# A change to a kernel

A Trainium2 kernel in raw Bass. Each change is traced through the code before it is run; then its result is given, and at the end why.

## The inputs

From the reference program:

~~~python
kernel_name = 'mk_vit_tower_d2_tok_img256_r4_e4b103'
~~~

The reference program's inputs, by name, type and shape:

~~~text
x: float32 [4, 3, 224, 224]
L0_tok_ln1_g: float32 [192]
L0_tok_ln1_b: float32 [192]
L0_tok_W1: float32 [192, 64]
L0_tok_b1: float32 [64]
L0_tok_ln2_g: float32 [64]
L0_tok_ln2_b: float32 [64]
L0_tok_Wp1: float32 [64, 64]
L0_tok_bp1: float32 [64]
L0_tok_lnp_g: float32 [64]
L0_tok_lnp_b: float32 [64]
L0_tok_Wp2: float32 [64, 64]
L0_tok_bp2: float32 [64]
L0_attn_wq: float32 [64, 64]
L0_attn_wk: float32 [64, 64]
L0_attn_wv: float32 [64, 64]
L0_attn_wa: float32 [64, 128]
L0_attn_wg: float32 [64, 64]
L0_attn_wo: float32 [64, 64]
L0_attn_gn_weight: float32 [64]
L0_attn_gn_bias: float32 [64]
L0_attn_bias: float32 [64]
L0_ffn_sW1: float32 [64, 64]
L0_ffn_sb1: float32 [64]
L0_ffn_sW2: float32 [64, 128]
L0_ffn_sb2: float32 [128]
L0_ffn_sW3: float32 [128, 64]
L0_ffn_sb3: float32 [64]
L0_ffn_eW1: float32 [4, 64, 128]
L0_ffn_eb1: float32 [4, 128]
L0_ffn_eW2: float32 [4, 128, 64]
L0_ffn_eb2: float32 [4, 64]
L0_ffn_eW3: float32 [4, 64, 64]
L0_ffn_eb3: float32 [4, 64]
L0_ffn_gW: float32 [64, 4]
L0_ffn_gb: float32 [4]
L1_attn_Q: float32 [8, 32, 64]
L1_attn_K: float32 [8, 32, 64]
L1_attn_VO: float32 [8, 64, 64]
L1_ffn_router_w: float32 [8, 64]
L1_ffn_w1: float32 [8, 64, 64]
L1_ffn_b1: float32 [8, 64]
L1_ffn_w2: float32 [8, 64, 64]
L1_ffn_b2: float32 [8, 64]
~~~

## The kernel

This version passes the check below. Parts that the changes do not touch are left out, as marked.

~~~python
from contextlib import ExitStack
import numpy as np
import concourse.bass as bass
from concourse import mybir
from concourse.alu_op_type import AluOpType as ALU
F32 = mybir.dt.float32
F32R = mybir.dt.float32r
ACT = mybir.ActivationFunctionType
AX = mybir.AxisListType
B, C, IMG, PS = 4, 3, 224, 8
NP = IMG // PS
TOK = NP * NP
HALF = TOK // 2
HCOL = NP // 2
D = 64
FEAT = C * PS * PS
KF = FEAT // 2
REP = 3
# ... lines 19 to 21 left out
HEADS, R = 8, 32
# ... lines 23 to 28 left out
GT = 98
NGT = HALF // GT
NQ = 2 * NGT
HROWS = 98
OJ, OC = 2, HCOL // 2
GROUPS = 7
class Tally:
# ... lines 36 to 40 left out
    def now(self):
        return self.reg + self.n
# ... lines 43 to 45 left out
    before = {t: t.n for t in per}
# ... lines 47 to 63 left out
TABLE_B = [("ident", 128), ("center", 128), ("mean", 128), ("router", R), ("mw1", PAIRS * 128),
# ... lines 65 to 74 left out
def build(nc, x, table_a, table_b, out):
    ctx = ExitStack()
    with ctx:
        def sem(name):
            return ctx.enter_context(nc.semaphore(name))
# ... lines 80 to 82 left out
        H = sb(ctx, "H", [128, B, HALF])
# ... lines 84 to 136 left out
        zi = sb(reg2, "zi", [GT, NQ])
        part = sb(reg2, "part", [GT, 3, NQ * D])
        acc = sb(reg2, "acc", [GT, 2, NQ * D])
        OUT = sb(reg2, "OUT", [GT, 2 * B, NQ * D])
# ... lines 141 to 158 left out
        P = ctx.enter_context(nc.psum_tensor("P", [128, 8, 512], F32))
        def bank(n, w=HALF):
            return P[:, n, 0:w]
        def A(name, rows=128):
            lo, hi = COLS_A[name]
            return wa[0:rows, lo:hi]
        def Bt(name, rows=128):
            lo, hi = COLS_B[name]
            return wb[0:rows, lo:hi]
        def col(name, n=0, rows=128):
            lo = COLS_A[name][0] + n
            return wa[0:rows, lo:lo + 1]
        def square_buf(S):
            return sqm if S == 5 else sq
        def rstd_buf(S):
            return rsm if S == 5 else rs
        TOK2, POOL3, GATE, MOE0, ATT, MOE1 = range(6)
        pixels_in, wa_in, wb_in = sem("pixels_in"), sem("wa_in"), sem("wb_in")
        xf_in = [sem(f"xf_in{b}") for b in range(B)]
        vec_step, act_step = sem("vec_step"), sem("act_step")
        split0, split1, high_done, w0_split, w1_split = sem("split0"), sem("split1"), sem("high_done"), sem("w0_split"), sem("w1_split")
        w1_full, w1_ready, wp1_full, wp1_ready = sem("w1_full"), sem("w1_ready"), sem("wp1_full"), sem("wp1_ready")
        eps_set, woy_ready, sel0_ready, sel1_ready = sem("eps_set"), sem("woy_ready"), sem("sel0_ready"), sem("sel1_ready")
        stats_ready, sd_ready, xn_ready = sem("stats_ready"), sem("sd_ready"), sem("xn_ready")
        turned, xT_ready, patch_full, t0_done = sem("turned"), sem("xT_ready"), sem("patch_full"), sem("t0_done")
        vo_full, vb_ready = sem("vo_full"), sem("vb_ready")
        squared_vec = sem("squared_vec")
        centred, squared, var_full, rstd_ready, normed = (sem("centred"), sem("squared"), sem("var_full"),
                                                          sem("rstd_ready"), sem("normed"))
        main_full, silu_ready, h0_ready = sem("main_full"), sem("silu_ready"), sem("h0_ready")
        h_ready = sem("h_ready")
        rows_cleared = sem("rows_cleared")
        logits_out, logits_turned = sem("logits_out"), sem("logits_turned")
        logits_full, expo_in, expo_out, gates_ready = (sem("logits_full"), sem("expo_in"), sem("expo_out"),
                                                       sem("gates_ready"))
        hid_full, hid_done = sem("hid_full"), sem("hid_done")
        wbc_full, wbc_done, moe_full = sem("wbc_full"), sem("wbc_done"), sem("moe_full")
        qk_full, qk_hi, qk_lo = sem("qk_full"), sem("qk_hi"), sem("qk_lo")
        xv_full, xv_done, slots_set = sem("xv_full"), sem("xv_done"), sem("slots_set")
        slot_in = [sem(f"slot_in{s}") for s in range(4)]
        value_in = [sem(f"value_in{s}") for s in range(4)]
        mrow_in = [sem(f"mrow_in{s}") for s in range(4)]
        rows_out = sem("rows_out")
        max_full, max_done, mhl_ready = sem("max_full"), sem("max_done"), sem("mhl_ready")
        turn_full, turn_done = sem("turn_full"), sem("turn_done")
        st_full, exp_done, av_done, ctx_done = sem("st_full"), sem("exp_done"), sem("av_done"), sem("ctx_done")
        proj_full, proj_done, block_done = sem("proj_full"), sem("proj_done"), sem("block_done")
        sums, grouped, summed, join_full = sem("sums"), sem("grouped"), sem("summed"), sem("join_full")
        stored = [sem(f"stored{b}") for b in range(B)]
# ... lines 208 to 213 stand in the diff
            for b in range(B + 1):
                if b >= 1:
                    for p in range(E0 // 2):
                        for h in range(2):
                            index["l2", b - 1, p, h] = n
                            n += 1
                    for h in range(2):
                        index["s2", b - 1, h] = n
                        n += 1
                    index["wT", b - 1] = n
                    n += 1
                if b < B:
                    index["s1", b] = n
                    n += 1
                    for e in range(E0):
                        for h in range(2):
                            index["l1", b, e, h] = n
                            n += 1
            base = n
            order = [("g1", c, p, h) for c in range(3) for p in range(PAIRS) for h in range(2)]
            order += [("wT1", b) for b in range(B)] + [("g1", 3, p, h) for p in range(PAIRS) for h in range(2)]
            order += [("out", b, part) for b in range(B) for part in range(2)]
            for n, key in enumerate(order):
                index[key] = base + n
            return index, base
        HID, HID1 = hid_index()
        def ring(k):
# ... lines 241 to 243 left out
        def wait_centred(engine, S, b):
            if S == TOK2:
                engine.wait_ge(t0_done, GROUPS)
            elif S == POOL3:
                engine.wait_ge(main_full, b + 1)
            else:
                engine.wait_ge(centred, 4 * (S - GATE) + b + 1)
        def bias_of(S):
            return biasc[:, S - POOL3:S - POOL3 + 1] if S in (POOL3, GATE, MOE0) else None
        def rows_bank(S, b):
            return bank(4 + b if S == MOE0 else b)
        def var_bank(S, b):
            return bank(b if S == MOE0 else 4 + b)
        @block.sync
        def _(sync):
# ... lines 259 to 264 left out
            for b in range(B):
                sync.wait_ge(normed, 4 * ATT + b + 1)
# ... lines 267 to 269 left out
            def fill_stacks(i, s):
                rows = slice(s * R, (s + 1) * R)
                for dst, src in ((Qs[0:R, s, :], QKH[rows, 0, i, :]), (Qs[R:2 * R, s, :], QKH[rows, 0, i, :]),
                                 (Qs[2 * R:3 * R, s, :], QKL[rows, 0, i, :]),
                                 (Ks[0:R, s, :], QKH[rows, 1, i, :]), (Ks[R:2 * R, s, :], QKL[rows, 1, i, :]),
                                 (Ks[2 * R:3 * R, s, :], QKH[rows, 1, i, :])):
# ... lines 276 to 311 left out
            rows = out.rearrange("b (k i h j cd) d -> b i k h j (cd d)", k=REP, i=NP, h=2, j=OJ)
            for b in range(B):
                sync.wait_ge(hid_done, HID["out", b, 1] + 1)
                for j in range(OJ):
                    for k in range(REP):
                        sync.dma_start(rows[b, :, k, :, j, :], OT[j * NP:(j + 1) * NP, b, :, :]).then_inc(stored[b], 16)
# ... lines 318 to 320 left out
        def _(scalar):
            scalar.dma_start(wa[:, 0:EARLY_A], table_a[:, 0:EARLY_A]).then_inc(wa_in, 16)
            steps = Tally()
# ... lines 324 to 330 left out
                                         bias=col("ln1_b", k, KF), scale=col("ln1_g", k, KF)).then_inc(xT_ready, 1)
            def tokens_out(g, p):
                scalar.wait_ge(patch_full, g + 1)
                nc.scalar.activation(
                    state.rearrange("p b (j i) -> p b j i", i=NP)[:, :, bass.ds(2 * g, 2), :].rearrange("p b j i -> p j b i"),
                    P[:, 4 + p, 0:2 * T].rearrange("p (j b i) -> p j b i", j=2, b=B), ACT.Identity,
                    bias=b1c[:, :]).then_inc(t0_done, 1)
            scalar.wait_ge(eps_set, 1)
            scalar.wait_ge(wa_in, 16)
            scalar.wait_ge(w1_ready, 1)
            deviations(0, 0)
            deviations(1, 1)
            turned_patches(0, 0)
            def cycle(g, p):
                deviations(g + 1, 1 - p)
                turned_patches(g, p)
                tokens_out(g - 1, 1 - p)
            def two(i):
                cycle(2 * i + 1, 1)
                cycle(2 * i + 2, 0)
            repeat(scalar, 0, 2, {}, two)
            cycle(5, 1)
            turned_patches(6, 0)
            tokens_out(5, 1)
            tokens_out(6, 0)
            def norm(S):
                for b in range(2):
# ... lines 358 to 379 stand in the diff
                    scalar.wait_ge(normed, 4 * S + b + 1)
                    for h in range(2):
                        nc.scalar.activation(xs[0:D, b, h * HALF:(h + 1) * HALF], xhat[h * D:(h + 1) * D, b, :], ACT.Copy)\
                          .then_inc(high_done, 1)
            high_parts(MOE0, xs0)
            def exponents(gate, n):
                src, dst = (gate.dif, gate.ex) if n == 0 else (gate.d21, gate.e21)
                nc.scalar.activation(dst, src, ACT.Exp).then_inc(expo_out, 1)
            def hidden(key, dst, func, bias=None, rows=128, width=HALF):
                k = HID[key]
                scalar.wait_ge(hid_full, k + 1)
                nc.scalar.activation(dst, P[0:rows, ring(k)[0], 0:width], func, **({} if bias is None else dict(bias=bias)))\
                  .then_inc(hid_done, 1)
            for b in range(B + 1):
                if b >= 1:
                    c = b - 1
                    if c >= 1:
                        scalar.wait_ge(moe_full, c)
                    if c == 0:
                        scalar.wait_ge(expo_in, 2)
                        exponents(gate0, 1)
                    for p in range(E0 // 2):
                        for h in range(2):
                            hidden(("l2", c, p, h), h2[:, p, h, :], ACT.Relu, col("eb2", p))
                    for h in range(2):
                        hidden(("s2", c, h), s2[:, h, :], ACT.Relu, col("sb2"))
                    hidden(("wT", c), wT0[:, :], ACT.Copy, rows=96)
# ... lines 407 to 416 left out
            norm(ATT)
            for b in range(B):
                for k in range(8):
                    qk, group, h = k // 4, k // 2 % 2, k % 2
                    scalar.wait_ge(qk_full, 8 * b + k + 1)
                    nc.scalar.activation(QKH[:, qk, 2 * b + group, h * HALF:(h + 1) * HALF], bank(4 + k % 4), ACT.Copy)\
# ... lines 423 to 433 left out
            def context_out(n, first):
# ... lines 435 to 437 left out
                nc.scalar.activation(CT[:, :], bank(6), ACT.Copy).then_inc(ctx_done, 1)
# ... lines 439 to 447 left out
            def group_out(i):
                scalar.wait_ge(sums, 3 * i + 3)
                nc.scalar.activation(OUT[:, i, :], acc[:, 0, :], ACT.Copy).then_inc(grouped, 1)
# ... lines 451 to 453 left out
            norm(MOE1)
            high_parts(MOE1, xs1)
# ... lines 456 to 464 left out
            def gelus(b):
                for p in range(PAIRS):
                    for h in range(2):
                        hidden(("g1", b, p, h), g1[:, b, p, h, :], ACT.Gelu, Bt("mb1")[:, p:p + 1])
            for b in range(3):
                gelus(b)
            for b in range(B):
                hidden(("wT1", b), wT1[:, b, :], ACT.Copy, rows=96)
# ... lines 473 to 477 left out
        def _(pool):
            def heads(i, first=False, final=False):
                for s, (dst, a, b_) in enumerate(((acc[:, 0, :], part[:, 0, :], part[:, 1, :]),
# ... lines 481 to 487 left out
                    nc.gpsimd.tensor_tensor(dst, a, b_, ALU.add).then_inc(sums, 1)
# ... lines 489 to 494 left out
        def _(pe):
            def mm(dst, lhsT, rhs, start=True, stop=True, **more):
                return nc.tensor.matmul(dst, lhsT, rhs, start=start, stop=stop, **more)
            pe.wait_ge(wa_in, 16)
            w1_t = A("w1_t", D)
            for k in range(2):
                mm(P[0:KF, 7, k * D:(k + 1) * D], w1_t[:, k * KF:(k + 1) * KF], A("c64", D))
            for h in range(2):
                last = mm(P[h * D:(h + 1) * D, 7, FEAT:FEAT + 1], A("c64", D), A("b1", D))
            last.then_inc(w1_full, 1)
            def turn(g, p):
                pe.wait_ge(xn_ready, g + 1)
                for q in range(4):
                    for k in range(2):
                        last = nc.tensor.transpose(P[0:KF, 2 * p + k, q * T:(q + 1) * T], xn[:, p, q, k * KF:(k + 1) * KF],
                                                   A("ident", T)[:, 0:T])
                last.then_inc(turned, 1)
            def project(g, p):
                pe.wait_ge(xT_ready, 2 * g + 2)
                for k in range(2):
                    for h in range(2):
                        last = mm(P[h * D:(h + 1) * D, 4 + p, 0:2 * T], w1c[:, k, :], xT[:, p, k, 2 * T * h:2 * T * (h + 1)],
                                  k == 0, k == 1)
                last.then_inc(patch_full, 1)
            turn(0, 0)
            pe.wait_ge(w1_ready, 1)
            def two(i):
                turn(2 * i + 1, 1)
                project(2 * i, 0)
                turn(2 * i + 2, 0)
# ... lines 525 to 541 stand in the diff
            last.then_inc(vo_full, 1)
            mm(P[:, 1, 0:128], A("wp1_t"), Bt("center"))
            mm(P[:, 2, 0:128], A("wp2_t"), Bt("center"))
            mm(P[:, 2, 128:256], A("wo_t"), Bt("center"))
            for n, name in enumerate(("bp1", "bp2", "abias")):
                last = mm(P[:, 1, 128 + n:129 + n], Bt("center"), col(name))
            last.then_inc(wp1_full, 1)
            norm(TOK2)
# ... lines 550 to 563 stand in the diff
            for b in range(B):
                pe.wait_ge(normed, 4 * GATE + b + 1)
                mm(bank(b), A("wg"), xhat[:, b, :]).then_inc(main_full, 1)
# ... lines 567 to 576 stand in the diff
            def logits(weights, gate, S):
                for b in range(B):
                    pe.wait_ge(normed, 4 * S + b + 1)
                    last = mm(P[b * R:(b + 1) * R, 4, 0:HALF], weights, xhat[:, b, :])
                last.then_inc(logits_full, 1)
                pe.wait_ge(logits_out, 1 + (S == MOE1))
                for ct in range(NGT):
                    last = nc.tensor.transpose(P[0:GT, 4, ct * 128:(ct + 1) * 128], gate.lt[:, ct * GT:(ct + 1) * GT], Bt("ident"))
                last.then_inc(logits_turned, 1)
            def bank_of(key, first):
                k = HID[key]
                n, size = ring(k)
                if k - size >= first:
                    pe.wait_ge(hid_done, k - size + 1)
                elif k < size:
                    pe.wait_ge(h_ready, k + 1)
                return n
            def gate_rows(key, wsp, b, first):
                n = bank_of(key, first)
                for ct in range(NGT):
                    last = nc.tensor.transpose(P[0:96, n, ct * GT:(ct + 1) * GT], wsp[:, ct * B + b, :].bitcast(F32),
                                               Bt("ident", GT)[:, 0:GT])
                last.then_inc(hid_full, 1)
            ew2 = A("ew2").rearrange("p (e n) -> p e n", e=E0)
            ew3 = A("ew3").rearrange("p (e n) -> p e n", e=E0 // 2)
            sw2 = A("sw2").rearrange("p (h n) -> p h n", h=2)
            def first_layer(b):
                mm(bank(bank_of(("s1", b), 0)), A("sw1"), xhat[:, b, :]).then_inc(hid_full, 1)
# ... lines 605 to 607 left out
                for e in range(E0):
                    for h in range(2):
                        n = bank_of(("l1", b, e, h), 0)
                        for part in range(2):
                            last = mm(bank(n), ew1r[:, part, e, :], xs0[:, b, h * HALF:(h + 1) * HALF], part == 0, part == 1)
                        last.then_inc(hid_full, 1)
            def broadcast_gate(sel, rows, n):
# ... lines 615 to 617 left out
                mm(bank(banks[(n - first) % len(banks)]), sel, rows).then_inc(wbc_full, 1)
            logits(A("gw"), gate0, MOE0)
            first_layer(0)
            for b in range(B):
                for p in range(E0 // 2):
                    pe.wait_ge(hid_done, HID["l1", b, 2 * p + 1, 1] + 1)
                    for h in range(2):
                        n = bank_of(("l2", b, p, h), 0)
                        for e in range(2):
                            last = mm(P[e * D:(e + 1) * D, n, 0:HALF], ew2[:, 2 * p + e, :], h1[:, 2 * p + e, h, :])
                        last.then_inc(hid_full, 1)
                pe.wait_ge(hid_done, HID["s1", b] + 1)
                for h in range(2):
                    mm(bank(bank_of(("s2", b, h), 0)), sw2[:, h, :], s1[:, :]).then_inc(hid_full, 1)
                if b == 0:
                    pe.wait_ge(gates_ready, 1)
                gate_rows(("wT", b), gate0.wsp, b, 0)
                if b + 1 < B:
                    first_layer(b + 1)
                pe.wait_ge(hid_done, HID["wT", b] + 1)
                if b == 0:
                    pe.wait_ge(sel0_ready, 1)
                for m in range(2):
                    broadcast_gate(sel0r[:, 0, m, :], wT0[:, :], E0 * b + m)
                if b >= 1:
                    pe.wait_ge(h_ready, B + b)
                for part in range(2):
                    mm(bank(7), eb3r[:, part, :], wT0[:, :], part == 0, False, skip_group_check=True)
                for h in range(2):
                    mm(P[h * D:(h + 1) * D, 7, 0:HALF], A("sw3"), s2[:, h, :], False, False, skip_group_check=True)
                for m in range(E0):
                    if m + 2 < E0:
                        broadcast_gate(sel0r[:, 1, m, :], wT0[:, :], E0 * b + m + 2)
                    pe.wait_ge(wbc_done, E0 * b + m + 1)
                    h = m % 2
# ... lines 653 to 659 stand in the diff
                for k in range(8):
                    if 8 * b + k >= 4:
                        pe.wait_ge(qk_lo, 8 * b + k - 3)
                    mm(bank(4 + k % 4), qk[:, k // 4, k // 2 % 2, k % 2, :], xhat[:, b, :]).then_inc(qk_full, 1)
                pe.wait_ge(xf_in[b], 32)
                for t in range(NT):
                    last = nc.tensor.transpose(P[0:T, b, t * D:(t + 1) * D], XF[:, b, t * T:(t + 1) * T],
                                               A("ident", D)[:, 0:D])
                last.then_inc(xv_full, 1)
            pe.wait_ge(xv_done, B)
            pe.wait_ge(qk_lo, 8 * B)
            def max_tile(i, s, t, c, lead=None):
                if t == 0 and c == 0:
                    pe.wait_ge(slot_in[s], 96 * (i + 1))
                if lead is None:
                    pe.wait_ge(max_done, 14 * (4 * i + s) + 2 * t + c - 1)
                    n = c
                else:
                    n = LEAD_BANKS[lead % 3]
                    if lead >= 3:
                        pe.wait_ge(max_done, lead - 2)
                mm(P[0:T, n, 0:HALF], Qs[0:96, s, t * T:(t + 1) * T], Ks[0:96, s, c * HALF:(c + 1) * HALF]).then_inc(max_full, 1)
            def max_turn(i, s):
                pe.wait_ge(mhl_ready, 4 * i + s + 1)
                nc.tensor.transpose(P[0:2 * NT, 7, 0:T], mhl[:, :].bitcast(F32), Bt("ident", T)[:, 0:T]).then_inc(turn_full, 1)
            def score_tile(i, s, u, p, first):
                k = 7 * (4 * i + s) + u
                if u == 0:
                    pe.wait_ge(mrow_in[s], 16 * (i + 1))
                if not first:
                    pe.wait_ge(exp_done, k - 1)
                for c in range(2):
                    last = mm(P[0:T, 2 + 2 * p + c, 0:HALF], Ks[:, s, u * T:(u + 1) * T], Qs[:, s, c * HALF:(c + 1) * HALF])
                last.then_inc(st_full, 1)
            def context_tile(i, s, u, p, first):
# ... lines 695 to 700 left out
                for h in range(2):
                    last = mm(P[h * D:(h + 1) * D, 6, 0:HALF], XVs[:, s, u * D:(u + 1) * D], PT[:, p, h * HALF:(h + 1) * HALF],
                              u == 0, u == NT - 1, skip_group_check=True)
                last.then_inc(av_done, 1)
            def head_out(i, s, first, bank1_used):
# ... lines 706 to 712 left out
                for k in range(NGT):
                    tokens = CT[:, k * GT:(k + 1) * GT]
                    if k < NGT - 1:
                        mm(P[0:GT, 7, 2 * k * W:2 * (k + 1) * W], tokens, VBs[:, s, :])
                mm(P[0:GT, 7, 6 * W:7 * W], tokens, VBs[:, s, 0:W])
                pe.wait_ge(max_done, bank1_used)
                mm(P[0:GT, 1, HALF:HALF + W], tokens, VBs[:, s, W:2 * W]).then_inc(proj_full, 1)
# ... lines 720 to 728 left out
                            max_tile(*tile, 0)
                        if u == TURN and not (final and s == 3):
                            if not (first and s < 2):
                                pe.wait_ge(proj_done, 4 * i + s - 1)
                            max_turn(i + (s == 3), (s + 1) % 4)
                        if not (first and step == 0):
                            before = step - 1
                            context_tile(i if before >= 0 else i - 1, before // 7 % 4, before % 7, before % 2,
                                         first and before < 7)
                        if u == 2 and not (first and s == 0):
                            used = 14 * (4 * tile[0] + tile[1]) + 2 * tile[2] if more else 14 * NH
                            head_out(i if s else i - 1, (s - 1) % 4, first and s == 1, used)
                        if more:
                            if u == 3 and not (first and s == 0):
                                pe.wait_ge(block_done, 4 * i + s)
                            max_tile(*tile, 1)
            for j in range(LEAD):
                if j == 8:
                    max_turn(0, 0)
                for c in range(2):
                    max_tile(0, j // 7, j % 7, c, 2 * j + c)
            four_heads(0, first=True)
            repeat(pe, 1, 7, {}, four_heads)
            four_heads(7, final=True)
            context_tile(7, 3, 6, 1, False)
            head_out(7, 3, False, 14 * NH)
            for b in range(B):
                pe.wait_ge(summed, b + 1)
                for k in range(NGT):
                    for h in range(2):
# ... lines 759 to 765 stand in the diff
                    pe.wait_ge(h_ready, 3 * B + b + 1)
                n = bank_of(("out", b, part), HID1)
                c0, c1 = OUT_PARTS[part]
                for c in range(c0, c1):
                    w = OJ * NP
                    last = nc.tensor.transpose(P[0:w, n, (c - c0) * 128:(c - c0 + 1) * 128], Y[:, b, c * w:(c + 1) * w], Bt("ident"))
                last.then_inc(hid_full, 1)
            def hidden_layer(b):
                pe.wait_ge(split1, 2 * b + 2)
                for p in range(PAIRS):
                    for h in range(2):
                        n = bank_of(("g1", b, p, h), HID1)
                        for part in range(2):
                            last = mm(bank(n), mw1r[:, part, p, :], xs1[:, b, h * HALF:(h + 1) * HALF], part == 0, part == 1)
                        last.then_inc(hid_full, 1)
            AHEAD = 2
            def gate_of(m):
                if m < B * E1:
                    if m % E1 == 0:
                        pe.wait_ge(hid_done, HID["wT1", m // E1] + 1)
                    broadcast_gate(sel1r[:, m // 2 % PAIRS, m % 2, :], wT1[:, m // E1, :], B * E0 + m)
            mw2 = Bt("mw2").rearrange("p (e n) -> p e n", e=PAIRS)
            pe.wait_ge(w1_split, 1)
            for b in range(3):
                hidden_layer(b)
            pe.wait_ge(gates_ready, 2)
            pe.wait_ge(sel1_ready, 1)
# ... lines 793 to 796 left out
            for b in range(B):
                sums = MOE1_BANKS[b % 2]
                if b >= 2:
                    pe.wait_ge(h_ready, 3 * B + b - 1)
                for part in range(2):
                    mm(bank(sums), mb2r[:, part, :], wT1[:, b, :], part == 0, False, skip_group_check=True)
                for e in range(2 * PAIRS):
# ... lines 804 to 808 left out
                    last = mm(P[h * D:(h + 1) * D, sums, 0:HALF], mw2[:, e // 2, :], g1[:, b, e // 2, h, :], False,
# ... lines 810 to 816 left out
        def _(vector):
            steps = Tally()
            def own():
                vector.wait_ge(vec_step, steps.now())
            nc.vector.memset(eps[:, :], EPS).then_inc(eps_set, 1)
            nc.vector.memset(VB[:, :, :], 0.0).then_inc(vec_step, steps.one())
# ... lines 823 to 825 left out
            def stats(g, p):
                for q in range(4):
                    nc.vector.bn_stats(bst[:, p, q, :], pixels(g, q)).then_inc(vec_step, steps.one())
# ... lines 829 to 832 left out
            def apply(g, p):
                vector.wait_ge(sd_ready, g + 1)
                nc.vector.reciprocal(ri[:, p, :], sd[:, p, :]).then_inc(vec_step, steps.one())
# ... lines 836 to 857 left out
            repeat(vector, 0, 2, {steps: 10}, two)
            cycle(5, 1)
            apply(6, 0)
            def split_weights(hi, lo, w):
                nc.vector.tensor_copy(hi, w).then_inc(vec_step, steps.one())
                own()
                return nc.vector.tensor_tensor(lo, w, hi.bitcast(F32), ALU.subtract)
            def norm(S, between=None):
                for b in range(2, B):
                    wait_centred(vector, S, b)
                    rows = state[:, b, :] if S == TOK2 else xhat[:, b, :]
                    if S != TOK2:
                        if bias_of(S) is not None:
                            nc.vector.tensor_scalar(rows, rows_bank(S, b), bias_of(S), None, ALU.add).then_inc(vec_step, steps.one())
                        else:
                            nc.vector.tensor_copy(rows, rows_bank(S, b)).then_inc(vec_step, steps.one())
                        own()
                    nc.vector.tensor_tensor(square_buf(S)[:, b, :], rows, rows, ALU.mult).then_inc(squared_vec, 1)
                if between is not None:
                    between()
                for b in range(B):
                    vector.wait_ge(rstd_ready, 4 * S + b + 1)
                    rstd = rstd_buf(S)[:, b, :]
                    if bias_of(S) is not None:
                        ins = nc.vector.scalar_tensor_tensor(xhat[:, b, :], rows_bank(S, b), bias_of(S), rstd, ALU.add, ALU.mult)
                    else:
                        ins = nc.vector.tensor_tensor(xhat[:, b, :], state[:, b, :] if S == TOK2 else rows_bank(S, b), rstd,
                                                      ALU.mult)
                    if S == TOK2:
                        ins.then_inc(vec_step, steps.one())
                        own()
                        ins = nc.vector.tensor_scalar(xhat[:, b, :], xhat[:, b, :], col("ln2_g"), col("ln2_b"), ALU.mult, ALU.add)
                    ins.then_inc(normed, 1)
            def first_operands():
# ... lines 892 to 903 left out
                nc.vector.tensor_scalar(ycol[:, :], col("gn_w"), 0.0, col("gn_b"), ALU.mult, ALU.add).then_inc(vec_step, steps.one())
# ... lines 905 to 909 left out
                nc.vector.memset(gate0.wsp[:, :, :].bitcast(F32), 0.0).then_inc(vec_step, steps.one())
                split_weights(eb3r[:, 0, :], eb3r[:, 1, :], A("eb3", 96))
                split_weights(ew1r[:, 0, :, :], ew1r[:, 1, :, :], A("ew1").rearrange("p (e n) -> p e n", e=E0)).then_inc(w0_split, 1)
            norm(TOK2, first_operands)
            norm(POOL3)
            def tokenizer_out():
                for b in range(B):
                    vector.wait_ge(main_full, B + b + 1)
                    nc.vector.tensor_scalar(H[:, b, :], bank(4 + b), col("bp2"), None, ALU.add).then_inc(h0_ready, 1)
            norm(GATE, tokenizer_out)
            norm(MOE0)
            def tt(o, a, b_, op):
                nc.vector.tensor_tensor(o, a, b_, op).then_inc(vec_step, steps.one())
                own()
            def reduce(o, a, op):
                nc.vector.tensor_reduce(o, a, AX.X, op).then_inc(vec_step, steps.one())
                own()
            def low_part(xs, split, b):
                for h in range(2):
                    vector.wait_ge(high_done, (8 if xs is xs1 else 0) + 2 * b + h + 1)
# ... lines 930 to 932 left out
            def copy_logits(gate, n):
                vector.wait_ge(logits_full, n)
                nc.vector.tensor_copy(gate.lt[:, :], bank(4)).then_inc(logits_out, 1)
            def gating(gate, E, bias, idx, pair_softmax, asked, meanwhile):
                N = B * NGT * 2
                wide = [GT, N, E]
# ... lines 939 to 941 left out
                lg = P[0:GT, 4, 0:N // 2 * R].rearrange("p (n x) -> p n x", x=R)[:, :, 0:2 * E]
                if bias is None:
                    nc.vector.tensor_copy(gate.a.rearrange("p (n h) e -> p n (h e)", h=2), lg).then_inc(vec_step, steps.one())
                    own()
                else:
                    tt(gate.a.rearrange("p (n h) e -> p n (h e)", h=2), lg, bias.unsqueeze(1).broadcast_to([GT, N // 2, 2 * E]), ALU.add)
# ... lines 948 to 951 left out
                reduce(gate.m[:, :], gate.ex, ALU.add)
                nc.vector.reciprocal(gate.m[:, :], gate.m[:, :]).then_inc(vec_step, steps.one())
# ... lines 954 to 958 left out
                for r, s in zip(best, chosen):
# ... lines 960 to 964 left out
                    if r is best[0]:
                        nc.vector.scalar_tensor_tensor(gate.a[:, :, :], s, -2.0, probs, ALU.mult, ALU.add)\
                          .then_inc(vec_step, steps.one())
                        own()
                        probs = gate.a[:, :, :]
                if pair_softmax:
# ... lines 971 to 973 left out
                    nc.vector.tensor_scalar(gate.m[:, :], gate.e21, 1.0, None, ALU.add).then_inc(vec_step, steps.one())
                    own()
                    nc.vector.reciprocal(gate.v1[:, :], gate.m[:, :]).then_inc(vec_step, steps.one())
                    own()
                    tt(gate.v2[:, :], gate.e21, gate.v1[:, :], ALU.mult)
                else:
                    tt(gate.m[:, :], gate.v1[:, :], gate.v2[:, :], ALU.add)
                    nc.vector.tensor_scalar(gate.m[:, :], gate.m[:, :], 1e-12, None, ALU.max).then_inc(vec_step, steps.one())
                    own()
                    nc.vector.reciprocal(gate.m[:, :], gate.m[:, :]).then_inc(vec_step, steps.one())
# ... lines 984 to 988 left out
                tt(gate.p[:, :, :], gate.s1[:, :, :], gate.s2[:, :, :], ALU.add)
                w = gate.p.rearrange("p (n h) e -> p n (h e)", h=2)
                if gate is gate1:
                    vector.wait_ge(rows_cleared, 1)
                hi, lo = gate.wsp[:, :, 0:2 * E], gate.wsp[:, :, 32:32 + 2 * E]
                nc.vector.tensor_copy(hi, w).then_inc(vec_step, steps.one())
# ... lines 995 to 998 left out
            for b in range(B):
                vector.wait_ge(main_full, 3 * B + b + 1)
                nc.vector.scalar_tensor_tensor(H[:, b, :], bank(b), col("abias"), H[:, b, :], ALU.add, ALU.add)\
                  .then_inc(h_ready, 1)
            gating(gate0, E0, A("gb", GT), A("idx0", GT), True, {"logits": 1, "exp": 1},
                   lambda n: low_part(xs0, split0, n + 1))
            low_part(xs0, split0, 3)
            def times_gate(n, buf):
                vector.wait_ge(wbc_full, n + 1)
                first, banks = wbc_banks(n)
                nc.vector.tensor_tensor(buf, bank(banks[(n - first) % len(banks)]), buf, ALU.mult).then_inc(wbc_done, 1)
            for b in range(B):
# ... lines 1011 to 1013 left out
                nc.vector.scalar_tensor_tensor(H[:, b, :], bank(7), col("sb3"), H[:, b, :], ALU.add, ALU.add)\
                  .then_inc(h_ready, 1)
            norm(ATT)
            for n in range(8 * B):
# ... lines 1018 to 1020 left out
                nc.vector.tensor_tensor(QKL[cols], bank(4 + k % 4), QKH[cols].bitcast(F32), ALU.subtract).then_inc(qk_lo, 1)
            vector.wait_ge(xv_done, B)
            nc.vector.memset(Ks[96:98, :, :].bitcast(F32), 1.0).then_inc(slots_set, 1)
            def row_max(i, s, t, c, n=None):
                vector.wait_ge(max_full, 14 * (4 * i + s) + 2 * t + c + 1)
                nc.vector.tensor_reduce(mx[:, s % 2, c, t:t + 1], bank(c if n is None else n)[0:T, :], AX.X, ALU.max)\
                  .then_inc(max_done, 1)
            def minus_max(i, s, part_):
                if part_ == 0:
                    vector.wait_ge(max_done, 14 * (4 * i + s) + 14)
                    nc.vector.tensor_tensor(mxf[:, :], mx[:, s % 2, 0, :], mx[:, s % 2, 1, :], ALU.max).then_inc(vec_step, steps.one())
                elif part_ == 1:
                    own()
                    nc.vector.tensor_scalar(mhl[:, 0:NT], mxf[:, :], -1.0, None, ALU.mult).then_inc(vec_step, steps.one())
# ... lines 1035 to 1041 left out
            def divide_block(i, s, tile, first=False):
                if tile is None:
# ... lines 1044 to 1046 left out
                nc.vector.reciprocal(zi[:, NQ - 1:NQ], P[0:GT, 1, HALF + D:HALF + D + 1]).then_inc(vec_step, steps.one())
# ... lines 1048 to 1052 left out
                nc.vector.tensor_scalar(part[:, s % 3, (NQ - 1) * D:NQ * D], P[0:GT, 1, HALF:HALF + D], zi[:, NQ - 1:NQ], None,
                                        ALU.mult).then_inc(block_done, 1)
            def divide(i, s):
                got = P[0:GT, 7, 0:(NQ - 1) * (D + 1)].rearrange("p (t d) -> p t d", d=D + 1)
                nc.vector.reciprocal(zi[:, 0:NQ - 1], got[:, :, D]).then_inc(vec_step, steps.one())
                own()
                nc.vector.tensor_tensor(part[:, s % 3, 0:(NQ - 1) * D].rearrange("p (t d) -> p t d", d=D), got[:, :, 0:D],
                                        zi[:, 0:NQ - 1].unsqueeze(2).broadcast_to([GT, NQ - 1, D]), ALU.mult).then_inc(proj_done, 1)
            def image_sum(b):
                vector.wait_ge(grouped, 2 * b + 2)
                nc.vector.tensor_tensor(OUT[:, 2 * b, :], OUT[:, 2 * b, :], OUT[:, 2 * b + 1, :], ALU.add).then_inc(summed, 1)
# ... lines 1064 to 1079 left out
                        if u == 2 and not (first and s == 0):
                            divide_block(*done, tile if more else None, first)
                        if u == 3 and not (first and s == 0):
                            divide(*done)
                        if more:
                            row_max(*tile, 1)
                        if ahead % 7 == 6 and not (final and ahead >= 28):
                            minus_max(tile[0], tile[1], 0)
                        if ahead % 7 == 0 and not (final and ahead >= 29):
                            minus_max(*before, 2)
            for j in range(LEAD):
                if j in (7, 14):
                    for part_ in range(3):
                        minus_max(0, j // 7 - 1, part_)
                if j == 8:
                    max_rows(0, 0)
                for c in range(2):
                    row_max(0, j // 7, j % 7, c, LEAD_BANKS[(2 * j + c) % 3])
            four_heads(0, first=True)
            repeat(vector, 1, 7, {steps: 4 * 4}, four_heads)
            four_heads(7, final=True)
            vector.wait_ge(grouped, 2 * B - 1)
            vector.wait_ge(sums, 3 * (2 * B - 1) + 2)
            nc.vector.tensor_tensor(OUT[:, 2 * B - 1, :], OUT[:, 2 * B - 2, :], acc[:, 1, :], ALU.add).then_inc(vec_step, steps.one())
            divide_block(7, 3, None)
            divide(7, 3)
            vector.wait_ge(proj_done, NH)
            nc.vector.tensor_tensor(OUT[:, 2 * B - 2, :], OUT[:, 2 * B - 1, :], part[:, 0, :], ALU.add).then_inc(summed, 1)
            for b in range(B):
                vector.wait_ge(join_full, b + 1)
                nc.vector.tensor_tensor(H[:, b, :], bank(2 + b), H[:, b, :], ALU.add).then_inc(h_ready, 1)
            def operands():
                nc.vector.tensor_copy(sel1r[:, :, :, :], Bt("sel1", 96).rearrange("p (e h n) -> p e h n", e=PAIRS, h=2))\
                  .then_inc(sel1_ready, 1)
                split_weights(mb2r[:, 0, :], mb2r[:, 1, :], Bt("mb2", 96))
                split_weights(mw1r[:, 0, :, :], mw1r[:, 1, :, :], Bt("mw1").rearrange("p (e n) -> p e n", e=PAIRS))\
                  .then_inc(w1_split, 1)
            norm(MOE1, operands)
            low_part(xs1, split1, 0)
            copy_logits(gate1, 2)
            low_part(xs1, split1, 1)
            gating(gate1, E1, None, Bt("idx1", GT), False, {"logits": 2, "exp": 3}, lambda n: low_part(xs1, split1, 2))
            low_part(xs1, split1, 3)
            def block_sum(b):
                vector.wait_ge(moe_full, B + b + 1)
                tt(xhat[:, b, :], bank(MOE1_BANKS[b % 2]), xhat[:, b, :], ALU.add)
                def view(tile, order):
                    return tile[:, b, :].rearrange(order, c=OC, j=OJ)
                nc.vector.tensor_tensor(view(Y, "p (c j i) -> p c j i"), view(xhat, "p (j c i) -> p c j i"),
                                        view(H, "p (j c i) -> p c j i"), ALU.add).then_inc(h_ready, 1)
            for b in range(B):
                if b == 3:
                    vector.wait_ge(hid_done, HID["g1", 3, PAIRS - 1, 1] + 1)
                for e in range(E1):
                    times_gate(B * E0 + E1 * b + e, g1[:, b, e // 2, e % 2, :])
                    if b >= 1 and e == 1:
                        block_sum(b - 1)
            block_sum(B - 1)
class Gate:
    def __init__(self, tile, E):
        N = B * NGT * 2
        wide = {n: tile(f"gate{E}_{n}", [GT, N, E]) for n in ("a", "dif", "ex", "p", "s1", "s2")}
        flat = {n: tile(f"gate{E}_{n}", [GT, N]) for n in ("m", "v1", "v2", "d21", "e21")}
# ... lines 1143 to 1147 left out
        self.wsp = tile(f"gate{E}_wsp", [GT, B * NGT, 96], F32R)
def kernel(**inputs):
# ... lines 1150 to 1205 left out
    common = {"ident": eye, "center": diag(np.eye(D, dtype=np.float32) - ones), "mean": diag(ones)}
    table_a = table(COLS_A, WIDTH_A, {"ident": eye,
        "w1_t": features(tok["W1"]).transpose(2, 1, 0), "c64": common["center"][0:D, 0:D], "wp1_t": diag(tok["Wp1"].T), "wp2_t": diag(tok["Wp2"].T), "wo_t": diag(gate["wo"].T), "wp2": diag(tok["Wp2"]),
# ... lines 1209 to 1233 left out
~~~

## The check

Each version is built for the chip and then run in the instruction-level simulator with its race detector on. The run must end, and the outputs must be finite and agree with the reference within bounds. A version can fail by a data race, a semaphore race, a deadlock, NaN or inf, wrong values, a read of memory that it has not written, or a refusal by the build. The simulator fills memory that was never written with NaN and refuses most reads of bytes that still belong to an earlier tile.

## Change 1, to the kernel above

~~~diff
--- before.py
+++ after.py
@@ -208,6 +208,7 @@
         block = ctx.enter_context(nc.Block())
         LEAD_BANKS = (0, 1, 6)
         MOE1_BANKS = (7, 3)
+        LN_EXP, SILU = "natural_log_exp_and_others", "silu_and_others"
         OUT_PARTS = ((0, 4), (4, OC))
         def hid_index():
             index, n = {}, 0
@@ -358,22 +359,33 @@
                     wait_centred(scalar, S, b)
                     nc.scalar.activation(square_buf(S)[:, b, :], state[:, b, :] if S == TOK2 else rows_bank(S, b), ACT.Square,
                                          **({} if bias_of(S) is None else dict(bias=bias_of(S)))).then_inc(squared, 1)
-                for b in range(B):
+                logs = steps.now()
+                def log_of(b):
                     scalar.wait_ge(var_full, 4 * S + b + 1)
                     nc.scalar.activation(rstd_buf(S)[:, b, :], var_bank(S, b), ACT.Ln, bias=eps[:, :]).then_inc(act_step, steps.one())
-                for b in range(B):
-                    scalar.wait_ge(act_step, steps.now() - (B - 1 - b))
+                def rstd_of(b):
+                    scalar.wait_ge(act_step, logs + b + 1)
                     nc.scalar.activation(rstd_buf(S)[:, b, :], rstd_buf(S)[:, b, :], ACT.Exp, scale=-0.5).then_inc(rstd_ready, 1)
+                log_of(0)
+                for b in range(1, B):
+                    log_of(b)
+                    rstd_of(b - 1)
+                rstd_of(B - 1)
+            nc.scalar.preload_act_table_set(LN_EXP)
             norm(TOK2)
             norm(POOL3)
+            nc.scalar.preload_act_table_set(SILU)
             for b in range(B):
                 scalar.wait_ge(normed, 4 * POOL3 + b + 1)
                 nc.scalar.activation(act[:, b, :], xhat[:, b, :], ACT.Silu, bias=col("lnp_b"), scale=col("lnp_g"))\
                   .then_inc(silu_ready, 1)
+            nc.scalar.preload_act_table_set(LN_EXP)
             norm(GATE)
+            nc.scalar.preload_act_table_set(SILU)
             for b in range(B):
                 scalar.wait_ge(main_full, 2 * B + b + 1)
                 nc.scalar.activation(state[:, b, :], bank(b), ACT.Silu).then_inc(silu_ready, 1)
+            nc.scalar.preload_act_table_set(LN_EXP)
             norm(MOE0)
             def high_parts(S, xs):
                 for b in range(B):
@@ -525,17 +537,24 @@
                 project(2 * i + 1, 1)
             repeat(pe, 0, 3, {}, two)
             project(6, 0)
-            def norm(S, source=None, count=None):
-                if source is not None:
-                    for b in range(B):
-                        pe.wait_ge(source, count(b))
-                        mm(bank(b), Bt("center"), H[:, b, :]).then_inc(centred, 1)
+            def variance(S, b):
+                if b < 2:
+                    pe.wait_ge(squared, 2 * S + b + 1)
+                else:
+                    pe.wait_ge(squared_vec, 2 * S + b - 1)
+                mm(var_bank(S, b), Bt("mean"), square_buf(S)[:, b, :]).then_inc(var_full, 1)
+            def norm(S, rows=None):
                 for b in range(B):
-                    if b < 2:
-                        pe.wait_ge(squared, 2 * S + b + 1)
-                    else:
-                        pe.wait_ge(squared_vec, 2 * S + b - 1)
-                    mm(var_bank(S, b), Bt("mean"), square_buf(S)[:, b, :]).then_inc(var_full, 1)
+                    if rows is not None:
+                        rows(b)
+                    if b >= 1:
+                        variance(S, b - 1)
+                variance(S, B - 1)
+            def centre(count):
+                def rows(b):
+                    pe.wait_ge(h_ready, count(b))
+                    mm(bank(b), Bt("center"), H[:, b, :]).then_inc(centred, 1)
+                return rows
             pe.wait_ge(wb_in, 32)
             for h in range(2):
                 last = mm(P[h * D:(h + 1) * D, 0, 0:HEADS * D], A("fold", D), A("vo", D))
@@ -550,14 +569,14 @@
             pe.wait_ge(vb_ready, 1)
             pe.wait_ge(wp1_ready, 1)
             pe.wait_ge(woy_ready, 1)
-            for b in range(B):
+            def pool_rows(b):
                 pe.wait_ge(normed, 4 * TOK2 + b + 1)
                 mm(bank(b), wp1c[:, :], xhat[:, b, :]).then_inc(main_full, 1)
-            norm(POOL3)
-            for b in range(B):
+            def token_rows(b):
                 pe.wait_ge(silu_ready, b + 1)
                 mm(bank(b), wp2c[:, :], act[:, b, :]).then_inc(centred, 1)
-            norm(GATE)
+            norm(POOL3, pool_rows)
+            norm(GATE, token_rows)
             for b in range(B):
                 pe.wait_ge(act_step, 4 * GATE + b + 1)
                 mm(bank(4 + b), A("wp2"), act[:, b, :]).then_inc(main_full, 1)
@@ -567,10 +586,10 @@
             for b in range(B):
                 pe.wait_ge(h0_ready, b + 1)
                 mm(bank(4 + b), Bt("center"), H[:, b, :], True, False)
-            for b in range(B):
+            def gated_rows(b):
                 pe.wait_ge(silu_ready, B + b + 1)
                 mm(bank(4 + b), woyc[:, :], state[:, b, :], False, True).then_inc(centred, 1)
-            norm(MOE0)
+            norm(MOE0, gated_rows)
             for b in range(B):
                 pe.wait_ge(act_step, 4 * MOE0 + b + 1)
                 mm(bank(b), woy[:, :], state[:, b, :]).then_inc(main_full, 1)
@@ -653,7 +672,7 @@
                     last = mm(P[h * D:(h + 1) * D, 7, 0:HALF], ew3[:, m // 2, :], h2[:, m // 2, h, :], False,
                               m // 2 == E0 // 2 - 1, skip_group_check=True)
                 last.then_inc(moe_full, 1)
-            norm(ATT, h_ready, lambda b: B + b + 1)
+            norm(ATT, centre(lambda b: B + b + 1))
             qk = A("qk").rearrange("p (q g h n) -> p q g h n", q=2, g=2, h=2)
             for b in range(B):
                 pe.wait_ge(normed, 4 * ATT + b + 1)
@@ -759,7 +778,7 @@
                         last = mm(P[h * D:(h + 1) * D, 2 + b, k * GT:(k + 1) * GT], OUT[:, 2 * b, (2 * k + h) * D:(2 * k + h + 1) * D],
                                   Bt("ident", GT)[:, 0:GT])
                 last.then_inc(join_full, 1)
-            norm(MOE1, h_ready, lambda b: 2 * B + b + 1)
+            norm(MOE1, centre(lambda b: 2 * B + b + 1))
             logits(Bt("router"), gate1, MOE1)
             def turn_out(b, part):
                 if part == 0:
~~~

### Trace

1. The diff, hunk by hunk.
 - Names `LN_EXP` and `SILU` are added.
 - Scalar `norm`: the Ln and Exp loops become interleaved (`log_of`, `rstd_of`), touching `act_step`, `var_full`, `rstd_ready`, `rs`/`rsm`. `preload_act_table_set` calls are added around the norms.
 - PE `norm`: `variance(S, b-1)` is now issued after `rows(b)`. It touches `squared`, `squared_vec`, `var_full`, `var_bank`. `centre` waits on `h_ready` and increments `centred`.
 - `pool_rows` and `token_rows` move into the norms of POOL3 and GATE, `gated_rows` into MOE0.
 - ATT and MOE1 pass `centre(...)` with counts `B+b+1` and `2B+b+1`.

2. Scalar counts. The old wait was `steps.now() - (B - 1 - b)` after four Ln, that is logs+4-3+b = logs+b+1. The new wait is `logs + b + 1`, with `logs` taken before the first Ln. The order is Ln0, Ln1, Exp0, Ln2, Exp1, Ln3, Exp2, Exp3. Only Ln increments `act_step`, and it does so four times a norm, so `act_step >= 4*GATE+b+1` (9..12) still means Ln b of GATE has read its bank. Exp b waits for its own Ln b. Counts agree.

3. Table loads. The norms use Square, Ln and Exp. The Trainium skill's ScalarE page says `natural_log_exp_and_others` holds both exp and ln, and that a load precedes any activation that needs one. The preloads carry no memory operand or semaphore in the printed text. They raise no ordering question.

4. POOL3. Does variance 0 write bank 4 before Ln of TOK2 has read it? PE order is rows0, rows1, var0, rows2, var1, rows3, var2, var3. Rows b waits `normed` 4*TOK2+b+1, which follows `rstd_ready`, which follows Exp b and Ln b. Bank 4+b is thus read before variance b, since rows b comes first. The same chain covers `rs[b]`: the Vector read of it is over before `normed` rises, and so before Ln of POOL3 b. `sq[b]` is rewritten after `main_full` b+1, and PE matmuls complete in program order, so TOK2's variance has read it.
 Liveness: var0 waits `squared` 3, which is Scalar's square of image 0 after `main_full` 1. Var2 waits `squared_vec` 3, after `main_full` 3, issued by rows2. No cycle.

5. GATE. `token_rows(b)` waits `silu_ready` b+1, behind `normed` of POOL3 b, so bank b, bank 4+b and `rs[b]` are free for image b. The Silu of `xhat[2]` is complete before `centred` 3 lets Vector overwrite `xhat[2]`. Vector's `tokenizer_out` needs wp2 matmuls, whose wait is Ln b; Ln 2 and 3 need Vector squares, which come before `between()`. No cycle there either.

6. MOE0 swaps the banks: rows in 4+b, variance in b. `gated_rows(b)` waits `silu_ready` B+b+1, after Scalar's Silu read bank b, so variance b (later still) may write it. Banks 4..7 hold open sums begun with start True. Variance has its start in banks 0..3, and the Trainium skill's PSUM page limits the bit clear to the output's bank, so the open sums keep their bits. Closed.

7. ATT. Rows go to banks 0..3 and variances to 4..7. Bank 7 is the expert sum. Variance 3 follows rows3, which waited `h_ready` 8, raised after the bank 7 read for image 3. Banks 4..6 might be ring or gate-broadcast banks, but PE waited `wbc_done` through E0*3+E0 and `hid_done` of ("wT",3), before the centre matmuls. Since the last expert matmul needs those waits, no pending reader of 4..6 shows in the printed lines. Closed.

8. MOE1 needs its own look at banks. The join writes `P[h * D:(h + 1) * D, 2 + b, ...]`: images 0,1,2,3 in banks 2,3,4,5. Vector then does
 `nc.vector.tensor_tensor(H[:, b, :], bank(2 + b), H[:, b, :], ALU.add).then_inc(h_ready, 1)`.
 Earlier `h_ready` increments are 4 and 4, so these raise it to 9, 10, 11, 12. `centre` waits 2B+b+1 = 9+b, in agreement.
 Rows by hand: rows0 waits 9 and writes bank 0; rows1 waits 10 and writes bank 1; rows2 waits 11 and writes bank 2 (read at 9); rows3 waits 12 and writes bank 3 (read at 10). All safe.
 `var_bank(MOE1, b)` is 4+b. Variance 0 writes bank 4, issued after rows1, with only `h_ready >= 10` behind it. Vector's read of bank 4 is its add for image 2, whose completion is `h_ready` 11.

9. Is variance 0 held by something else until 11? Its wait is `squared >= 2*5+1 = 11`. That increment is Scalar's Square of image 0, which waits `centred` 4*(5-2)+1 = 13, raised by rows0 after `h_ready` 9. Scalar waits for nothing from Vector's image 2 add on that path. `squared_vec`, which would lie behind all four adds in Vector's program order, is used only for images 2 and 3. So nothing orders PE's write of bank 4 after Vector's read of bank 4.

10. Variance 1 repeats it: it follows rows2 (`h_ready` 11) and waits `squared` 12, and writes bank 5, which Vector reads for image 3 (`h_ready` 12). Unordered too. Variance 2 and 3 write banks 6 and 7, outside the join banks. Formerly all four centre matmuls, up to `h_ready` 12, preceded variance 0, which closed both pairs; the interleaving drops that. The PSUM page also warns that a TensorE write against a Vector access in one bank and quadrant is a collision.

11. Weighing. POOL3, GATE, MOE0 and ATT close, with no deadlock and no changed count. The MOE1 pairs on banks 4 and 5 have no ordering chain. In practice Scalar's square may take long enough for Vector to finish the image 2 add, so values may come out right, but a detector that goes by ordering should report it. The forecast is a data race in PSUM bank 4 between variance 0 and the join add of image 2.

Verdict before the run: it fails with a data race (chance of passing: 4 in 100).

### Result

The version failed with a data race.

~~~text
PsumBankConflict: PSUM bank conflict (core 0): PE WRITE(P) and the earlier Activation READ(P) both use PSUM bank 6, partitions 0-31, and nothing orders them: the earlier instruction is Activation instruction #157 and engine PE is only synchronized with Activation instructions through #156.
Prior Instruction I-899 : ACT Activation wait:S[var_full]>=19 out=[dt.float32@rs_set+784:[[1568, 128], [1, 392]]] in=[dt.float32@P_set+3072:[[4096, 128], [1, 392]], dt.float32@eps_set:[[1, 128], [1, 1]], 1, 0] func=ActivationFunctionType.Ln  update:S[act_step]++1
Current Instruction I-1944 :  PE Matmult out=[dt.float32@P_set+3072:[[4096, 128], [1, 392]]] in=[dt.float32@xhat_set:[[1568, 128], [1, 392]], dt.float32@wa_set+3441:[[4804, 128], [1, 128]]] start_tensor_calc=True stop_tensor_calc=True tile_size=(128, 128) tile_position=(0, 0)  update:S[qk_full]++1
~~~

## Trying a fix

The message names the Activation read, `var_full>=19` = 4*ATT+3: Ln of image 2, `P` offset 3072, bank 6. The PE write, updating `qk_full`, is the query/key matmul for image 0, k=2, `bank(4 + k % 4)`. Its guard is `normed` 17, which follows Exp 0. Formerly all four Ln preceded Exp 0; `log_of`/`rstd_of` now give Ln0, Ln1, Exp0, Ln2, Exp1, Ln3, Exp2, Exp3, so only banks 4 and 5 are free. Bank 7 (k=3) has the same gap. PE needs Exp 1 before k=2 and Exp 2 before k=3; `rstd_ready` supplies both in the Scalar engine's order and leaves the interleaving whole. Separately, steps 8 to 10 hold for MOE1: variance 0 needs `h_ready` 11 and variance 1 needs 12, so the counts given to `centre` must run ahead.

~~~diff
--- before.py
+++ after.py
@@ -678,4 +678,6 @@
                 pe.wait_ge(normed, 4 * ATT + b + 1)
                 for k in range(8):
+                    if b == 0 and k in (2, 3):
+                        pe.wait_ge(rstd_ready, 4 * ATT + k)
                     if 8 * b + k >= 4:
                         pe.wait_ge(qk_lo, 8 * b + k - 3)
@@ -779,5 +781,5 @@
                                   Bt("ident", GT)[:, 0:GT])
                 last.then_inc(join_full, 1)
-            norm(MOE1, centre(lambda b: 2 * B + b + 1))
+            norm(MOE1, centre(lambda b: 2 * B + min(b + 2, B)))
             logits(Bt("router"), gate1, MOE1)
             def turn_out(b, part):
~~~

The waits are `rstd_ready` 18 and 19, behind Ln 2 and Ln 3. PE has issued every ATT variance by then, so no cycle arises. MOE1 rows wait for `h_ready` 10, 11, 12, 12; variances 0 and 1 then follow the reads of banks 4 and 5, and Vector makes all four adds before its MOE1 norm. The remaining risk is left-out buffer placement: `XF` is filled behind `normed` 17, which no longer implies that the later variances have read `sq`. Chance of passing: 80 in 100.

The patched version passed the check.

The pass confirms that no reported race is left with both hunks in; the patched version was not run on a chip. Neither hunk ran alone, so the MOE1 one is not proven needed by a run. The patch cures both faults and keeps the interleaving. It is a little stricter than it has to be: `rstd_ready` 18 and 19 wait for an Exp after the needed Ln, and MOE1's row 0 waits for `h_ready` 10 where 9 is enough. The remark on `XF` and `sq` was a guess at left-out placement; the check reported nothing there.

## Why change 1 failed

The deciding rule is that two engines' accesses to one PSUM bank and quadrant must be ordered. It stands in the message and in the Trainium skill's PSUM page. Before the change, `normed` 17 implied all four Ln reads, because Scalar finished the Ln loop before its first Exp; for image 0 that order alone protected the QK matmuls k=2 and k=3, in banks 6 and 7, as the `qk_lo` wait starts at k=4. The PSUM page says that overlap gives a collision error and wrong reads, so a chip would be exposed to harm as well.

The trace in hindsight. The verdict of a data race was right, but by a cause other than the reported one. Steps 8 to 10 decided it with MOE1's banks 4 and 5, while the simulator stopped earlier, in ATT.

Step 7 went through the variances and the older readers but never the QK writes after the norm, so its "Closed" does not hold for ATT. Step 11, "POOL3, GATE, MOE0 and ATT close", repeats it. Step 2 listed the new order but drew no consequence from Exp0 preceding Ln2.

The MOE1 pairs recount as unordered in the code; no run reports them. The patched version orders them: rows 1 and 2 wait for `h_ready` 11 and 12, so variances 0 and 1 follow Vector's reads of banks 4 and 5. Step 2's "Only Ln increments" and step 3 on preloads rest partly on unprinted lines.

To carry over. When a loop pair on one engine is interleaved, list every wait elsewhere that relied on the first loop finishing before the second, including the work that reuses those PSUM banks after the block. Recheck each bank against the latest read its wait still implies.
